# A change to a kernel

A Trainium2 kernel in raw Bass. Each change is traced through the code before it is run; then its result is given, and at the end why.

## The inputs

From the reference program:

~~~python
kernel_name = 'mk_gps_d2_gnn_r64_a6e6fc'
~~~

The reference program's inputs, by name, type and shape:

~~~text
x: float32 [1024, 512]
src: int32 [16384]
dst: int32 [16384]
edge_weight: float32 [16384]
L0_gnn_weight: float32 [512, 512]
L0_mix_ln1_g: float32 [2, 512]
L0_mix_ln1_b: float32 [2, 512]
L0_mix_ln2_g: float32 [2, 512]
L0_mix_ln2_b: float32 [2, 512]
L0_mix_Wq: float32 [2, 512, 512]
L0_mix_bq: float32 [2, 512]
L0_mix_Wk: float32 [2, 512, 512]
L0_mix_bk: float32 [2, 512]
L0_mix_Wv: float32 [2, 512, 512]
L0_mix_bv: float32 [2, 512]
L0_mix_Wo: float32 [2, 512, 512]
L0_mix_bo: float32 [2, 512]
L0_mix_proj: float32 [2, 256, 64]
L0_mix_W1: float32 [2, 512, 2048]
L0_mix_b1: float32 [2, 2048]
L0_mix_W2: float32 [2, 2048, 512]
L0_mix_b2: float32 [2, 512]
L0_ffn_wg: float32 [512, 8]
L0_ffn_bg: float32 [8]
L0_ffn_w1: float32 [8, 512, 1024]
L0_ffn_w3: float32 [8, 512, 1024]
L0_ffn_w2: float32 [8, 1024, 512]
L1_gnn_fc_w: float32 [512, 512]
L1_gnn_fc_b: float32 [512]
L1_gnn_w1_1: float32 [512, 512]
L1_gnn_w2_1: float32 [512, 512]
L1_gnn_b_1: float32 [512]
L1_gnn_w1_2: float32 [512, 512]
L1_gnn_w2_2: float32 [512, 512]
L1_gnn_b_2: float32 [512]
L1_mix_W_v: float32 [512, 512]
L1_mix_W_theta: float32 [512, 512]
L1_ffn_Wa: float32 [3, 160, 160]
L1_ffn_ba: float32 [3, 160]
L1_ffn_Ws: float32 [3, 160, 160]
L1_ffn_bs: float32 [3, 160]
~~~

## The kernel

This version passes the check below. Parts that the changes do not touch are left out, as marked.

~~~python
from contextlib import ExitStack
import math
import numpy as np
import concourse.bass as bass
from concourse import mybir
F32 = mybir.dt.float32
F32R = mybir.dt.float32r
I32 = mybir.dt.int32
U32 = mybir.dt.uint32
ALU = mybir.AluOpType
ACT = mybir.ActivationFunctionType
AX_X = mybir.AxisListType.X
P = 128
N = 1024
D = 512
NT = N // P
NK = D // P
HALF = 512
# ... lines 19 to 24 stand in the diff
MLP = 4
EXPERTS, EF = 8, 1024
FB = EF // D
VISITS = 15
CHUNKS = 23
PAIRS = 8
RING = 4
DEPTH = 2
# ... lines 33 to 37 left out
GE_LO = GE - P
# ... lines 39 to 42 left out
BLK = 2048
SLOTS = 3
# ... lines 45 to 51 left out
def weight_stream():
    order = []
# ... lines 54 to 60 left out
BLOCK_AT = {key: b for b, key in enumerate(STREAM)}
# ... lines 62 to 70 stand in the diff
            stages += [("kd" + s, 8, "AD"), ("qd" + s, 8, "D"), ("eT_a" + s, 4, "D"), ("ctx" + s, 1, "D"), ("csum" + s, 1, "A"),
                       ("o_a" + s, 4, "D"), ("eT_b" + s, 4, "D"), ("o_b" + s, 4, "D")]
        stages += [(f"o_T{l}", 8, "AD"), (f"wo{l}", 8, "D"), (f"y2_T{l}", 8, "AD")]
        for fb in range(MLP):
            stages += [(f"up{l}.{fb}", 8, "A"), (f"down{l}.{fb}", 8, "D")]
    stages += [("gnn", 8, "D"), ("xt_T", 8, "AD"), ("gate", 1, "D"), ("rank", 1, "D"), ("xT0", visit_tiles(0), "AD")]
# ... lines 77 to 80 left out
            stages.append((f"hT{v - 1}", 2 * visit_tiles(v - 1), "AD"))
        stages.append((f"u0.{v}", n, "D"))
        if v:
            stages.append((f"down_e{v - 1}", visit_tiles(v - 1), "A"))
        stages.append((f"g1.{v}", n, "A"))
        if v + 1 < VISITS:
            stages.append((f"xT{v + 1}", visit_tiles(v + 1), "AD"))
        stages.append((f"u1.{v}", n, "D"))
    stages += [(f"hT{VISITS - 1}", 2 * visit_tiles(VISITS - 1), "AD"), (f"down_e{VISITS - 1}", visit_tiles(VISITS - 1), "A")]
# ... lines 90 to 103 left out
    first, who, acts, dones = {}, [], [], []
    for name, count, engines in stages:
        first[name] = len(who)
# ... lines 107 to 111 left out
JOB, WHO, ACTS, DONES = job_plan()
# ... lines 113 to 117 left out
def gps_network(nc, a, out):
# ... lines 119 to 123 left out
    hg_dram = nc.dram_tensor("hg_dram", (N, D), F32, kind="Internal").ap()
    key_dram = nc.dram_tensor("key_dram", (NE,), F32, kind="Internal").ap()
    table_w = nc.dram_tensor("table_w", (TABLE + P, 1), F32, kind="Internal").ap()
    table_c = nc.dram_tensor("table_c", (TABLE + P, 1), F32, kind="Internal").ap()
    slots_x = nc.dram_tensor("slots_x", (CHUNKS * P, D), F32, kind="Internal").ap()
# ... lines 129 to 138 left out
        for fb in range(MLP):
# ... lines 140 to 158 left out
        for fb in range(MLP):
# ... lines 160 to 163 left out
        slot_order += [f"cnt{g}.{q}" for q in range(4)] + [f"gw1.{g}", f"gw2.{g}"]
# ... lines 165 to 171 stand in the diff
    raw_no, split_no, split_count = {}, {}, 0
    for i, b in enumerate(blocks):
        raw_no[b.name] = i
# ... lines 175 to 177 left out
    with ExitStack() as ctx:
        ctx.enter_context(nc.allow_non_contiguous_dma(reason="short parameter vectors laid out as columns"))
        def sem(name):
            return ctx.enter_context(nc.semaphore(name))
        top = [(nc.sbuf_base + 63) // 64 * 64]
        def region(nbytes):
            at = top[0]
            top[0] += (nbytes + 63) // 64 * 64
            assert top[0] <= nc.sbuf_usable_end, (top[0], nc.sbuf_usable_end)
            return at
        def place(name, shape, dtype=F32, at=None):
            size = 4
            for s in shape[1:]:
                size *= s
            return nc.alloc_sbuf_tensor_at(name, shape, dtype, offset=region(size) if at is None else at)
# ... lines 193 to 204 stand in the diff
        h_split = place("h_split", [P, 2, 2, 5, HALF], F32R, at_a + 4 * 12 * HALF)
        at_g = region(4 * NT * D)
# ... lines 207 to 231 stand in the diff
        proj_nat = place("proj_nat", [P, 2, 2, DH])
        proj = place("proj", [P, 2, NBF])
        rowv = place("rowv", [P, 3, D])
        colv = place("colv", [P, DEPTH, 40])
# ... lines 236 to 240 left out
        trash = place("trash", [P, 1])
# ... lines 242 to 251 left out
        wg_raw = place("wg_raw", [P, NK, EXPERTS])
        wg = place("wg", [P, 2, NK, EXPERTS], F32R)
        bg = place("bg", [P, EXPERTS])
# ... lines 255 to 300 left out
        y_T = place("y_T", [2 * GE_LO, N], F32, at_w + 4 * 2 * BLK)
# ... lines 302 to 311 left out
        job_full = sem("job_full")
        job_act = sem("job_act")
        job_done = sem("job_done")
        raw_full = [sem("raw_full0"), sem("raw_full1")]
        squared = sem("squared")
        hidden = sem("hidden")
        qexp_done = sem("qexp_done")
        hi_done = sem("hi_done")
        lo_done = sem("lo_done")
        scaled = sem("scaled")
# ... lines 322 to 327 stand in the diff
        var_ready = sem("var_ready")
        std_ready = sem("std_ready")
        ln_ready = sem("ln_ready")
# ... lines 331 to 333 left out
        hg_stored = sem("hg_stored")
        keys_ready = sem("keys_ready")
        trash_zeroed = sem("trash_zeroed")
# ... lines 337 to 343 stand in the diff
        proj_loaded = sem("proj_loaded")
# ... lines 345 to 351 left out
        slots_zeroed = sem("slots_zeroed")
# ... lines 353 to 374 left out
        ROWS = ["bv0", "bo0", "b20", "bv1", "bo1", "b21", "fc_b", "b_1", "b_2"]
# ... lines 376 to 389 left out
        def _(sp):
# ... lines 391 to 400 left out
            def load(r):
# ... lines 402 to 407 left out
                elif r >= 2 and blocks[r - 2].name in ("deg2", "deg3"):
                    sp.wait_ge(job_full, JOB["deg"] + 1)
                elif r >= 2:
                    free_raw(r)
                if b.name == "hg0":
                    sp.wait_ge(hg_stored, 16 * NT)
                if b.name == "adj0":
                    for s in added:
# ... lines 416 to 429 stand in the diff
                n, at = visit_tiles(v), visit_chunk(v) * P
                sp.dma_start(x_slot[:, v % 2, 0:n, :], slots_x[at:at + n * P, :].rearrange("(t p) d -> p t d", p=P))\
                    .then_inc(x_slot_loaded[v % 2], 16)
            sp.wait_ge(experts_ready, 1)
            for name in ("adj2", "adj3"):
                sp.wait_ge(lo_done, split_no[name] + 1)
            expert = {}
            for b, (v, which, fb) in enumerate(STREAM):
# ... lines 438 to 446 left out
                src = a["L0_ffn_" + which][bass.ds(expert[v], 1)]
                if which == "w2":
                    src = src[:, fb * D:(fb + 1) * D, :].rearrange("o (k p) n -> p (o k) n", p=P)
# ... lines 450 to 463 left out
        def _(pe):
            def bank(n):
                return PS[:, n % BANKS, :]
            def open_job(n):
                if n >= BANKS and "D" in WHO[n - BANKS]:
                    pe.wait_ge(job_done, DONES[n - BANKS])
                elif n >= BANKS:
                    pe.wait_ge(job_act, ACTS[n - BANKS])
# ... lines 472 to 483 left out
            def feature_job(n, act, s, m, c):
                open_job(n)
                for k in range(NK):
                    w = slice(k * D + m * P, k * D + m * P + P)
                    t = slice(k * N + c * HALF, k * N + c * HALF + HALF)
                    mm = split_mm(bank(n), W[:, s, 0, w], W[:, s, 1, w], act[:, 0, t], act[:, 1, t], k == 0, k == NK - 1)
                mm.then_inc(job_full, 1)
# ... lines 491 to 497 left out
            def token_job(n, act, s, t):
                open_job(n)
                token_mms(n, act, s, t).then_inc(job_full, 1)
            def table_job(n, act, s, half):
                open_job(n)
                for r in range(NT):
                    w = slice(r * 256 + half * P, r * 256 + half * P + P)
                    x = slice(r * D, (r + 1) * D)
                    mm = split_mm(bank(n), W[:, s, 0, w], W[:, s, 1, w], act[:, 0, x], act[:, 1, x], r == 0, r == NT - 1)
                mm.then_inc(job_full, 1)
# ... lines 508 to 521 left out
            def all_transposes(stage, src, ready, count):
                for c in range(2):
                    pe.wait_ge(ready, count + c)
                    for j in range(NK):
                        transpose_job(JOB[stage] + 4 * c + j, src, c, j)
            pe.wait_ge(consts, 1)
# ... lines 528 to 535 stand in the diff
            for q in range(3):
# ... lines 537 to 543 stand in the diff
                for i in range(2):
                    mm = pe.transpose(bank(n)[:, i * P:(i + 1) * P], proj_nat[:, i, :, :].rearrange("p a d -> p (a d)"), ident[:, :])
                mm.then_inc(job_full, 1)
                evacuated(f"y_T{l}", 8)
# ... lines 548 to 554 stand in the diff
                    for t in range(NT):
# ... lines 556 to 558 left out
                                           head_sel[:, :], start=True, stop=True)
# ... lines 560 to 566 stand in the diff
                for t in range(NT):
# ... lines 568 to 619 left out
                for c in range(2):
                    evacuated(f"o_b{l}.3", 4)
                    for j in range(NK):
                        transpose_job(JOB[f"o_T{l}"] + 4 * c + j, o_tok, c, j)
# ... lines 624 to 644 stand in the diff
            n = JOB["gate"]
# ... lines 646 to 859 left out
        def _(act):
            def bank(n):
                return PS[:, n % BANKS, :]
            def ask_row(name, after_job):
                if after_job is not None:
                    act.wait_ge(job_done, DONES[after_job])
                act.dma_start(rowv[:, row_at[name] % 3, :], row_src[name].partition_broadcast(P)).then_inc(row_loaded[row_at[name] % 3], 16)
            def split_hi(name):
# ... lines 868 to 873 stand in the diff
                act.activation(W[:, s % SLOTS, 0, :], raw[:, raw_no[name] % 2, :], ACT.Copy).then_inc(hi_done, 1)
# ... lines 875 to 878 left out
            def hi_transposed(stage, op, scale=1.0, bias=0.0):
                for c in range(2):
                    for j in range(NK):
                        n = JOB[stage] + 4 * c + j
                        act.wait_ge(job_full, n + 1)
                        dst = op[:, 0, j * N + c * HALF:j * N + (c + 1) * HALF]
                        if scale is None:
                            act.activation(dst, bank(n), ACT.Identity, scale=bias[0][:, j:j + 1], bias=bias[1][:, j:j + 1])\
                               .then_inc(job_act, 1)
                        else:
                            act.activation(dst, bank(n), ACT.Copy).then_inc(job_act, 1)
            def hi_slot(stage, name):
                s = slot_of[name]
                if s >= SLOTS:
                    act.wait_ge(job_full, slot_last_job[slot_order[s - SLOTS]] + 1)
                for k in range(NK):
                    n = JOB[stage] + k
# ... lines 896 to 925 stand in the diff
                act.activation(proj[DH:P, 1, :], bank(n)[DH:P, 0:NBF], ACT.Copy, scale=NORMALIZER).then_inc(job_act, 1)
                split_hi(f"wk{l}")
                for i, (x, dst) in enumerate((("q", q_T), ("k", k_T))):
                    for j in range(8):
# ... lines 930 to 932 left out
                        act.activation(dst[:, m, c * HALF:(c + 1) * HALF], bank(n), ACT.Identity,
                                       bias=colv[:, l, 8 + 4 * i + m:9 + 4 * i + m]).then_inc(job_act, 1)
# ... lines 935 to 944 left out
                for hp in range(HEADS // 2):
# ... lines 946 to 950 left out
                    def query_exp(t):
                        n = JOB["qd" + s] + t
                        act.wait_ge(job_done, DONES[n])
                        act.activation(G[:, t, :], G[:, t, :], ACT.Exp).then_inc(qexp_done, 1)
# ... lines 955 to 957 left out
                    for h in range(2):
                        act.activation(kd[:, h, :, :], kd[:, h, :, :], ACT.Exp, bias=nkmax[:, h:h + 1]).then_inc(kexp_done, 1)
                    for t in range(4, NT):
                        query_exp(t)
# ... lines 962 to 972 stand in the diff
                        m = fb * 4 + j // 2
                        act.wait_ge(job_full, n + 1)
                        act.activation(G[:, j, :], bank(n), ACT.Gelu, bias=colv[:, l, 24 + m:25 + m]).then_inc(job_act, 1)
# ... lines 976 to 989 left out
            LN1 = 4 * DEPTH + 3
# ... lines 991 to 997 stand in the diff
                split_hi(f"adj{q}")
# ... lines 999 to 1007 left out
            def released(b):
# ... lines 1009 to 1011 left out
                else:
                    stage = f"down_e{v}" if which == "w2" else f"{'g' if which == 'w1' else 'u'}{fb}.{v}"
# ... lines 1014 to 1128 left out
        def _(dve):
            def bank(n):
                return PS[:, n % BANKS, :]
            count = [0]
            def link(ins, loop=0):
                count[0] += 1
                ins.then_inc(dchain, 1)
                dve.wait_ge(dchain, count[0] + loop)
            def layer_norm(i, c, dst):
                for q in range(4):
                    ins = dve.bn_stats(stats[:, q, :], X[:, 4 * c + q, :])
                link(ins)
                for q in range(4):
                    ins = dve.bn_aggr(mv[:, 4 * c + q, :], stats[:, q, :])
                ins.then_inc(var_ready, 1)
                dve.wait_ge(std_ready, i)
                link(dve.reciprocal(rstd[:, 4 * c:4 * c + 4], sd[:, 4 * c:4 * c + 4]))
                for q in range(4):
                    t = 4 * c + q
                    ins = dve.tensor_scalar(dst[:, t, :], X[:, t, :], mv[:, t, 0:1], rstd[:, t:t + 1], ALU.subtract, ALU.mult)
                ins.then_inc(ln_ready, 1)
            def lo_transposed(stage, op, gb=None):
                for c in range(2):
                    for j in range(NK):
                        n = JOB[stage] + 4 * c + j
                        at = slice(j * N + c * HALF, j * N + (c + 1) * HALF)
                        if gb is not None:
                            dve.wait_ge(job_act, ACTS[n])
                            link(dve.tensor_scalar(tmp[:, j % 2, :], bank(n), gb[0][:, j:j + 1], gb[1][:, j:j + 1], ALU.mult, ALU.add))
                            dve.tensor_tensor(op[:, 1, at], tmp[:, j % 2, :], op[:, 0, at].bitcast(F32), ALU.subtract).then_inc(job_done, 1)
                        else:
                            dve.wait_ge(job_act, ACTS[n])
                            dve.tensor_tensor(op[:, 1, at], bank(n), op[:, 0, at].bitcast(F32), ALU.subtract).then_inc(job_done, 1)
            def lo_slot(stage, name):
                s = slot_of[name] % SLOTS
                for k in range(NK):
                    n = JOB[stage] + k
                    at = slice(k * D, (k + 1) * D)
                    dve.wait_ge(job_act, ACTS[n])
                    dve.tensor_tensor(W[:, s, 1, at], bank(n), W[:, s, 0, at].bitcast(F32), ALU.subtract).then_inc(job_done, 1)
# ... lines 1169 to 1190 stand in the diff
            for c in range(2):
# ... lines 1192 to 1197 stand in the diff
            link(ins)
            for i in range(2):
# ... lines 1200 to 1213 stand in the diff
                        at = src[:, j // 2, (j % 2) * HALF:(j % 2 + 1) * HALF]
                        dve.wait_ge(job_act, ACTS[n])
# ... lines 1216 to 1222 stand in the diff
                    if t == 0:
                        dve.wait_ge(job_act, ACTS[JOB[f"dk{l}"]])
# ... lines 1225 to 1228 left out
                for hp in range(HEADS // 2):
# ... lines 1230 to 1272 left out
                    dve.wait_ge(job_act, ACTS[JOB["csum" + s]])
                    for t in range(4):
                        normalise(t)
                    for t in range(4, NT):
# ... lines 1277 to 1283 stand in the diff
                    dve.wait_ge(job_full, n + 1)
                    link(dve.tensor_tensor(X[:, t, :], X[:, t, :], bank(n), ALU.add))
                    dve.tensor_tensor(X[:, t, :], X[:, t, :], rowv[:, row_at[f"bo{l}"] % 3, :], ALU.add).then_inc(job_done, 1)
# ... lines 1287 to 1303 stand in the diff
                        if fb + 1 < MLP:
                            dve.tensor_tensor(X[:, t, :], X[:, t, :], bank(n), ALU.add).then_inc(job_done, 1)
                        else:
                            row_wait(f"b2{l}")
                            link(dve.tensor_tensor(X[:, t, :], X[:, t, :], bank(n), ALU.add))
                            dve.tensor_tensor(X[:, t, :], X[:, t, :], rowv[:, row_at[f"b2{l}"] % 3, :], ALU.add).then_inc(job_done, 1)
# ... lines 1310 to 1317 stand in the diff
                raw_wait(dve, f"x{h}")
                dve.tensor_tensor(X[:, 4 * h:4 * h + 4, :].rearrange("p t n -> p (t n)"),
# ... lines 1320 to 1325 stand in the diff
                n = JOB["gnn"] + t
                dve.wait_ge(job_full, n + 1)
                dve.tensor_tensor(X[:, t, :], X[:, t, :], bank(n), ALU.add).then_inc(job_done, 1)
                if t % 4 == 3:
                    dve.wait_ge(job_done, DONES[n])
# ... lines 1331 to 1335 left out
            sc, ex1, ex2, oh1, oh2, wk = (g8[:, i, :, :] for i in (0, 2, 3, 4, 5, 1))
# ... lines 1337 to 1625 left out
        def _(pool):
            count = [0]
            def link(ins):
                count[0] += 1
                ins.then_inc(pchain, 1)
                pool.wait_ge(pchain, count[0])
            def lo(name):
                r = raw_no[name]
# ... lines 1634 to 1640 stand in the diff
                pool.tensor_tensor(lo_at, raw[:, r % 2, :], hi_at.bitcast(F32), ALU.subtract).then_inc(lo_done, 1)
            link(pool.memset(ident[:, :], 0.0))
            pool.affine_select(out=ident[:, :], in_=ident[:, :], compare_op=ALU.not_equal, fill=1.0, base=0,
                               pattern=[[-1, P]], channel_multiplier=1)
# ... lines 1645 to 1658 left out
            pool.affine_select(out=before_e[:, :, :], in_=ones[:, 0:(EXPERTS + 1) * EXPERTS].rearrange("p (j e) -> p j e", e=EXPERTS),
                               compare_op=ALU.is_gt, fill=0.0, base=0, pattern=[[1, EXPERTS + 1], [-1, EXPERTS]], channel_multiplier=0)
            pool.affine_select(out=upper[:, :], in_=ones[:, :], compare_op=ALU.is_gt, fill=0.0, base=0,
# ... lines 1662 to 1703 stand in the diff
                    c = scattered[0]
                    if c == EC:
# ... lines 1706 to 1751 stand in the diff
            for q in range(4):
                lo(f"adj{q}")
            pool.wait_ge(slots_ready, 1)
            for t in range(NT):
                for c in range(2):
                    pool.indirect_dma_start(out=slots_x, out_offset=bass.IndirectOffsetOnAxis(ap=slot_ix[:, c, t:t + 1].bitcast(U32), axis=0),
                                            in_=G[:, t, :], in_offset=None).then_inc(scattered_x, 16)
# ... lines 1759 to 1770 left out
            def gcn_scale(g, which):
                name = f"gw{which}.{g}"
                beta = float(np.log(1.0 / (g + 1) + 1.0))
                by = 0.1 if which == 2 else 1.0
                r = raw_no[name]
# ... lines 1776 to 1785 stand in the diff
            for tile in (w1_a, w1_r, w2_n):
# ... lines 1787 to 1821 left out
            def rest_split(layer, i):
# ... lines 1823 to 1825 left out
                pool.wait_ge(job_act, ACTS[n])
                if SPLITS[layer, i] > 1:
                    pool.wait_ge(h_split_pool, SPLITS[layer, i] - 1)
                link(pool.tensor_copy(both, full))
# ... lines 1830 to 1836 stand in the diff
    import concourse.bacc as _bacc
# ... lines 1838 to 1849 left out
~~~

## The check

Each version is built for the chip and then run in the instruction-level simulator with its race detector on. The run must end, and the outputs must be finite and agree with the reference within bounds. A version can fail by a data race, a semaphore race, a deadlock, NaN or inf, wrong values, a read of memory that it has not written, or a refusal by the build. The simulator fills memory that was never written with NaN and refuses most reads of bytes that still belong to an earlier tile. The race detector takes semaphore waits and drains, with what follows from them, as order. Queue order serves between TensorE's matmuls and transposes, except in the row-tile case below; on another engine it does not order a compute instruction's write after an earlier compute instruction's read, whatever the distance. It also counts as data races, when nothing orders them, two engines on one PSUM bank and 32-partition quadrant, reads included; two matmuls from different row tiles of one tiling mode into one bank and quadrant; and two Pool instructions in which different Q7 cores both read or both write the same 16 partitions, the cores being counted from each operand's start partition. A wait on an engine's compute instruction covers its earlier compute instructions. Most reads of SBUF or PSUM bytes last written under another tensor's name are refused, padding included.

## Change 1, to the kernel above

~~~diff
--- before.py
+++ after.py
@@ -19,6 +19,8 @@
 NE = 16384
 EC = NE // P
 EB = 4
+EG = 16
+EARLY_BATCHES = 8
 TABLE = N * N
 HEADS, DH, NBF = 8, 64, 256
 VW = DH + 1
@@ -62,9 +64,12 @@
 ON_DVE = [b < 3 or b % 3 == 0 for b in range(len(STREAM))]
 LO_COUNT = [sum(1 for c in range(b + 1) if ON_DVE[c] == ON_DVE[b]) for b in range(len(STREAM))]
 def job_plan():
-    stages = [("xn_T", 8, "AD"), ("gnn_w_T", 4, "AD"), ("hg", 8, "A"), ("edge_T", 1, "D")]
+    stages = [("xn_T", 8, "AD"), ("gnn_w_T", 4, "AD"), ("par_T", 1, "D"), ("hg", 4, "A"), ("y_T0", 8, "AD"), ("hg_late", 4, "A"),
+              ("edge_T", 1, "D")]
     for l in range(DEPTH):
-        stages += [(f"y_T{l}", 8, "AD"), (f"proj{l}", 1, "A"), (f"q{l}", 8, "A"), (f"dq{l}", 1, "A"), (f"k{l}", 8, "A"),
+        if l:
+            stages.append((f"y_T{l}", 8, "AD"))
+        stages += [(f"proj{l}", 1, "A"), (f"q{l}", 8, "A"), (f"dq{l}", 1, "A"), (f"k{l}", 8, "A"),
                    (f"dk{l}", 1, "A"), (f"v{l}", 8, "D"), (f"vsum{l}", 1, "A")]
         for hp in range(HEADS // 2):
             s = f"{l}.{hp}"
@@ -165,7 +170,7 @@
     slot_of = {name: i for i, name in enumerate(slot_order)}
     slot_last_job = {b.name: b.last_job for b in blocks}
     slot_last_job["kv"] = JOB["xkv"] + 7
-    slot_last_job["gnn_w"] = JOB["hg"] + 7
+    slot_last_job["gnn_w"] = JOB["hg_late"] + 3
     slot_last_job["l1_wv"] = JOB["xwv"] + 7
     slot_last_job["l1_wth"] = JOB["theta"] + 7
     slot_last_job["l1_fc"] = JOB["h"] + 7
@@ -193,12 +198,12 @@
         X = place("X", [P, NT, D])
         at_a = region(2 * 4 * 4096)
         op_a = place("op_a", [P, 2, 4096], F32R, at_a)
-        kd = place("kd", [P, 2, NT, NBF], F32, at_a)
-        o_tok = place("o_tok", [P, NT, D], F32, at_a + 4 * 4096)
         at_b = region(2 * 4 * 4096)
         op_b = place("op_b", [P, 2, 4096], F32R, at_b)
-        q_T = place("q_T", [P, NK, N], F32, at_b)
-        k_T = place("k_T", [P, NK, N], F32, at_b + 4 * 4096)
+        kd = place("kd", [P, 2, NT, NBF], F32, at_b)
+        o_tok = place("o_tok", [P, NT, D], F32, at_b + 4 * 4096)
+        q_T = place("q_T", [P, NK, N], F32, at_a)
+        k_T = place("k_T", [P, NK, N], F32, at_a + 4 * 4096)
         xwv = place("xwv", [P, NT, D], F32, at_b)
         theta = place("theta", [P, NT, D], F32, at_b + 4 * 4096)
         h_full = place("h_full", [P, 2, 2, 3, HALF], F32, at_a)
@@ -207,25 +212,28 @@
         G = place("G", [P, NT, D], F32, at_g)
         at_w = region(4 * SLOTS * 2 * BLK)
         W = place("W", [P, SLOTS, 2, BLK], F32R, at_w)
+        hg = place("hg", [P, NT, D], F32, at_w + 4 * 2 * 2 * BLK)
         raw = place("raw", [P, 2, BLK])
         at_v = region(4 * NT * HEADS * VW)
         V = place("V", [P, NT, HEADS, VW], F32, at_v)
         zero = place("zero", [P, 4096], F32, at_v)
-        key_row = place("key_row", [P, EB, P], F32, at_v)
-        w_row = place("w_row", [P, EB, P], F32, at_v + 2048)
-        same = place("same", [P, EB, P], F32, at_v + 4096)
-        picked = place("picked", [P, EB, P], F32, at_v + 6144)
-        edge_int = place("edge_int", [P, 2, P], I32, at_v + 8192)
-        edge_f = place("edge_f", [P, 5, P], F32, at_v + 10240)
+        key_row = place("key_row", [P, 2, EB, P], F32, at_v)
+        w_row = place("w_row", [P, 2, EB, P], F32, at_v + 4096)
+        picked = place("picked", [P, 2, EB, P], F32, at_v + 8192)
         at_e = region(4 * 4 * 4 * P)
         E_T = place("E_T", [P, 4, 4, P], F32, at_e)
         tmp = place("tmp", [P, 2, D], F32, at_e)
+        col_rows = place("col_rows", [2 * 40, P], F32, at_e)
+        edge_int = place("edge_int", [P, 2, P], I32, at_e + 4096)
+        edge_f = place("edge_f", [P, 5, P], F32, at_e + 5120)
         keycols = place("keycols", [P, 3, P])
         edge_ix = place("edge_ix", [P, 2, P], I32)
         edge_add = place("edge_add", [P, 2, P])
-        batch = place("batch", [P, 4, EB])
+        batch = place("batch", [P, 3, EG])
         ident = place("ident", [P, P])
-        lower = place("lower", [P, P])
+        at_o = region(4 * P)
+        order = place("order", [P, P], F32, at_o)
+        scaled_ident = place("scaled_ident", [P, P], F32, at_o)
         ones = place("ones", [P, P])
         eps_ones = place("eps_ones", [P, P])
         head_sel = place("head_sel", [P, 2])
@@ -322,6 +330,7 @@
         raw_added = sem("raw_added")
         x_loaded = sem("x_loaded")
         params_loaded = sem("params_loaded")
+        gate_loaded = sem("gate_loaded")
         nibble_loaded = sem("nibble_loaded")
         row_loaded = [sem(f"row_loaded{i}") for i in range(3)]
         consts = sem("consts")
@@ -337,7 +346,7 @@
         key_stored = sem("key_stored")
         edge_loaded = sem("edge_loaded")
         zeroed = sem("zeroed")
-        edge_row = sem("edge_row")
+        edge_row = [sem("edge_row0"), sem("edge_row1")]
         edge_row_free = sem("edge_row_free")
         edge_ready = sem("edge_ready")
         added = [sem("added_w"), sem("added_c")]
@@ -416,14 +425,33 @@
                         sp.wait_ge(s, 16 * EC)
                 n = b.source.shape[1]
                 sp.dma_start(raw[:, r % 2, :].rearrange("p (k n) -> p k n", k=n), b.source).then_inc(raw_full[r % 2], 16)
+            def edge_rows(b):
+                if b == 0:
+                    sp.wait_ge(zeroed, 64)
+                    sp.wait_ge(key_stored, 16)
+                if b == EARLY_BATCHES:
+                    sp.wait_ge(job_full, JOB["o_T0"])
+                if b >= 2:
+                    sp.wait_ge(edge_row_free, b - 1)
+                at = slice(b * EB * P, (b + 1) * EB * P)
+                sp.dma_start(key_row[:, b % 2, :, :].rearrange("p c j -> p (c j)"), key_dram[at].partition_broadcast(P))\
+                    .then_inc(edge_row[b % 2], 16)
+                sp.dma_start(w_row[:, b % 2, :, :].rearrange("p c j -> p (c j)"), a["edge_weight"][at].partition_broadcast(P))\
+                    .then_inc(edge_row[b % 2], 16)
             first_l1 = raw_no["deg0"]
             store_at = raw_no["gnn_w"] + 3
             for r in range(first_l1):
                 load(r)
                 if r == store_at:
                     for t in range(NT):
-                        sp.wait_ge(job_act, ACTS[JOB["hg"] + t])
-                        sp.dma_start(hg_dram[t * P:(t + 1) * P, :], G[:, t, :]).then_inc(hg_stored, 16)
+                        sp.wait_ge(job_act, ACTS[JOB["hg"] + t if t < 4 else JOB["hg_late"] + t - 4])
+                        sp.dma_start(hg_dram[t * P:(t + 1) * P, :], hg[:, t, :]).then_inc(hg_stored, 16)
+                    for b in range(EARLY_BATCHES):
+                        edge_rows(b)
+                for fb in range(MLP):
+                    if r == raw_no[f"down0.{fb}"] + 2:
+                        for b in range(EARLY_BATCHES + 6 * fb, EARLY_BATCHES + 6 * fb + 6):
+                            edge_rows(b)
             def load_x_slots(v):
                 if v >= 2:
                     sp.wait_ge(job_full, JOB[f"xT{v - 2}"] + visit_tiles(v - 2))
@@ -528,8 +556,15 @@
             all_transposes("xn_T", X, ln_ready, 1)
             weight_transpose("gnn_w_T", "gnn_w")
             evacuated("gnn_w_T", 4)
-            for t in range(NT):
+            n = JOB["par_T"]
+            pe.wait_ge(params_loaded, 16 * PARAMS_MIX)
+            open_job(n)
+            pe.transpose(bank(n)[:, 0:2 * 40], col_rows[:, :], ident[0:2 * 40, 0:2 * 40]).then_inc(job_full, 1)
+            for t in range(4):
                 token_job(JOB["hg"] + t, op_a, slot_of["gnn_w"] % SLOTS, t)
+            all_transposes("y_T0", G, ln_ready, 3)
+            for t in range(4, NT):
+                token_job(JOB["hg_late"] + t - 4, op_a, slot_of["gnn_w"] % SLOTS, t)
             pe.wait_ge(keys_ready, 1)
             n = JOB["edge_T"]
             open_job(n)
@@ -537,7 +572,8 @@
                 mm = pe.transpose(bank(n)[:, q * P:(q + 1) * P], edge_f[:, 2 + q, :], ident[:, :])
             mm.then_inc(job_full, 1)
             for l in range(DEPTH):
-                all_transposes(f"y_T{l}", G, ln_ready, 3 + 4 * l)
+                if l:
+                    all_transposes(f"y_T{l}", G, ln_ready, 3 + 4 * l)
                 n = JOB[f"proj{l}"]
                 pe.wait_ge(proj_loaded, 64 * (l + 1))
                 open_job(n)
@@ -548,7 +584,7 @@
                 for i, (x, w) in enumerate((("q", "wq"), ("k", "wk"))):
                     w_wait(f"{w}{l}")
                     for j in range(8):
-                        feature_job(JOB[f"{x}{l}"] + j, op_a, slot_of[f"{w}{l}"] % SLOTS, j // 2, j % 2)
+                        feature_job(JOB[f"{x}{l}"] + j, op_b, slot_of[f"{w}{l}"] % SLOTS, j // 2, j % 2)
                     n = JOB[f"d{x}{l}"]
                     pe.wait_ge(squared, 16 * l + 8 * i + 8)
                     open_job(n)
@@ -560,7 +596,7 @@
                     mm.then_inc(job_full, 1)
                 w_wait(f"wv{l}")
                 for t in range(NT):
-                    token_job(JOB[f"v{l}"] + t, op_a, slot_of[f"wv{l}"] % SLOTS, t)
+                    token_job(JOB[f"v{l}"] + t, op_b, slot_of[f"wv{l}"] % SLOTS, t)
                 n = JOB[f"vsum{l}"]
                 evacuated(f"v{l}", 8)
                 open_job(n)
@@ -624,21 +660,21 @@
                 evacuated(f"o_T{l}", 8)
                 w_wait(f"wo{l}")
                 for t in range(NT):
-                    token_job(JOB[f"wo{l}"] + t, op_b, slot_of[f"wo{l}"] % SLOTS, t)
+                    token_job(JOB[f"wo{l}"] + t, op_a, slot_of[f"wo{l}"] % SLOTS, t)
                 all_transposes(f"y2_T{l}", G, ln_ready, 5 + 4 * l)
                 evacuated(f"y2_T{l}", 8)
                 for fb in range(MLP):
                     w_wait(f"up{l}.{fb}")
                     for j in range(8):
-                        feature_job(JOB[f"up{l}.{fb}"] + j, op_a, slot_of[f"up{l}.{fb}"] % SLOTS, j // 2, j % 2)
+                        feature_job(JOB[f"up{l}.{fb}"] + j, op_b, slot_of[f"up{l}.{fb}"] % SLOTS, j // 2, j % 2)
                     w_wait(f"down{l}.{fb}")
                     pe.wait_ge(hidden, 8 * (MLP * l + fb) + 8)
                     for t in range(NT):
-                        token_job(JOB[f"down{l}.{fb}"] + t, op_b, slot_of[f"down{l}.{fb}"] % SLOTS, t)
+                        token_job(JOB[f"down{l}.{fb}"] + t, op_a, slot_of[f"down{l}.{fb}"] % SLOTS, t)
             pe.wait_ge(lo_done, split_no["hg1"] + 1)
             for t in range(NT):
                 w_wait(f"adj{t // 2}")
-                table_job(JOB["gnn"] + t, op_a, slot_of[f"adj{t // 2}"] % SLOTS, t % 2)
+                table_job(JOB["gnn"] + t, op_b, slot_of[f"adj{t // 2}"] % SLOTS, t % 2)
             all_transposes("xt_T", G, ln_ready, 4 * DEPTH + 3)
             evacuated("xt_T", 8)
             pe.wait_ge(wg_ready, 1)
@@ -868,6 +904,8 @@
                 s = slot_of[name]
                 if s >= SLOTS:
                     act.wait_ge(job_full, slot_last_job[slot_order[s - SLOTS]] + 1)
+                if name == "wk0":
+                    act.wait_ge(hg_stored, 16 * NT)
                 if name.startswith("gw"):
                     act.wait_ge(scaled, 2 * int(name[4]) + int(name[2]))
                 raw_wait(act, name)
@@ -896,30 +934,32 @@
                     act.wait_ge(job_full, n + 1)
                     act.activation(W[:, s % SLOTS, 0, k * D:(k + 1) * D], bank(n), ACT.Copy).then_inc(job_act, 1)
             for l in range(DEPTH):
-                at = 0
+                at = 40 * l
                 for name, cols in (("ln1_g", 4), ("ln1_b", 4), ("bq", 4), ("bk", 4), ("ln2_g", 4), ("ln2_b", 4), ("b1", 16)):
-                    act.dma_start(colv[:, l, at:at + cols], a["L0_mix_" + name][l].rearrange("(j p) -> p j", p=P))\
+                    act.dma_start(col_rows[at:at + cols, :], a["L0_mix_" + name][l].rearrange("(j p) -> j p", p=P))\
                         .then_inc(params_loaded, 16)
                     at += cols
-            act.dma_start(wg_raw[:, :, :], a["L0_ffn_wg"].rearrange("(k p) e -> p k e", p=P)).then_inc(params_loaded, 16)
-            act.dma_start(bg[:, :], a["L0_ffn_bg"].partition_broadcast(P)).then_inc(params_loaded, 16)
-            for i in range(3):
-                ask_row(ROWS[i], None)
-            act.wait_ge(params_loaded, 16 * PARAMS_MIX)
             act.wait_ge(consts, 1)
             for c in range(2):
                 ln_sqrt(1 + c, c)
             hi_transposed("xn_T", op_a)
             hi_slot("gnn_w_T", "gnn_w")
-            split_hi("wq0")
-            for t in range(NT):
-                n = JOB["hg"] + t
-                act.wait_ge(job_full, n + 1)
-                act.activation(G[:, t, :], bank(n), ACT.Copy).then_inc(job_act, 1)
+            for i in range(3):
+                ask_row(ROWS[i], None)
             for c in range(2):
                 ln_sqrt(3 + c, c)
+            def hg_out(stage, first):
+                for t in range(first, first + 4):
+                    n = JOB[stage] + t - first
+                    act.wait_ge(job_full, n + 1)
+                    act.activation(hg[:, t, :], bank(n), ACT.Copy).then_inc(job_act, 1)
+            hg_out("hg", 0)
+            act.wait_ge(job_done, DONES[JOB["par_T"]])
             for l in range(DEPTH):
-                hi_transposed(f"y_T{l}", op_a, None, (colv[:, l, 0:4], colv[:, l, 4:8]))
+                hi_transposed(f"y_T{l}", op_b, None, (colv[:, l, 0:4], colv[:, l, 4:8]))
+                if l == 0:
+                    split_hi("wq0")
+                    hg_out("hg_late", 4)
                 n = JOB[f"proj{l}"]
                 act.wait_ge(job_full, n + 1)
                 act.activation(proj[0:DH, 0, :], bank(n)[0:DH, 0:NBF], ACT.Copy, scale=NORMALIZER)
@@ -962,11 +1002,11 @@
                     n = JOB["csum" + s]
                     act.wait_ge(job_full, n + 1)
                     act.activation(csum[:, :, :].rearrange("p h d -> p (h d)"), bank(n)[:, 0:2 * VW], ACT.Copy).then_inc(job_act, 1)
-                hi_transposed(f"o_T{l}", op_b)
+                hi_transposed(f"o_T{l}", op_a)
                 split_hi(f"down{l}.0")
                 ln_sqrt(5 + 4 * l, 0)
                 ln_sqrt(6 + 4 * l, 1)
-                hi_transposed(f"y2_T{l}", op_a, None, (colv[:, l, 16:20], colv[:, l, 20:24]))
+                hi_transposed(f"y2_T{l}", op_b, None, (colv[:, l, 16:20], colv[:, l, 20:24]))
                 for fb in range(MLP):
                     for j in range(8):
                         n = JOB[f"up{l}.{fb}"] + j
@@ -991,7 +1031,7 @@
             for h in range(2):
                 act.wait_ge(job_full, JOB["up1.3"] + 8)
                 raw_wait(act, f"hg{h}")
-                act.activation(op_a[:, 0, h * BLK:(h + 1) * BLK], raw[:, raw_no[f"hg{h}"] % 2, :], ACT.Copy).then_inc(hi_done, 1)
+                act.activation(op_b[:, 0, h * BLK:(h + 1) * BLK], raw[:, raw_no[f"hg{h}"] % 2, :], ACT.Copy).then_inc(hi_done, 1)
             for i in range(3):
                 ask_row(ROWS[6 + i], JOB["down1.3"] + 7)
             for q in range(3):
@@ -1169,22 +1209,26 @@
             def row_wait(name):
                 dve.wait_ge(row_loaded[row_at[name] % 3], 16 * (row_at[name] // 3 + 1))
             def edge_batch(b):
-                cs = slice(b * EB, (b + 1) * EB)
-                dve.wait_ge(edge_row, 32 * (b + 1))
-                link(dve.tensor_tensor(same[:, :, :], key_row[:, :, :], keycols[:, 0, cs].unsqueeze(2).to_broadcast([P, EB, P]),
-                                       ALU.is_equal))
-                link(dve.tensor_tensor(picked[:, :, :], same[:, :, :], w_row[:, :, :], ALU.mult))
-                dve.tensor_reduce(edge_add[:, 0, cs], picked[:, :, :], AX_X, ALU.add).then_inc(edge_row_free, 1)
-                link(dve.tensor_reduce(edge_add[:, 1, cs], same[:, :, :], AX_X, ALU.add))
-                link(dve.tensor_tensor(picked[:, :, :], same[:, :, :], lower[:, :].unsqueeze(1).to_broadcast([P, EB, P]), ALU.mult))
-                link(dve.tensor_reduce(batch[:, 0, :], picked[:, :, :], AX_X, ALU.add))
-                link(dve.tensor_scalar(batch[:, 1, :], batch[:, 0, :], 0.0, None, ALU.is_equal))
+                dve.wait_ge(edge_row[b % 2], 32 * (b // 2 + 1))
+                for q in range(EB):
+                    mine = keycols[:, 0, b * EB + q:b * EB + q + 1]
+                    dve.scalar_tensor_tensor(out=picked[:, 0, q, :], in0=key_row[:, b % 2, q, :], scalar=mine, in1=w_row[:, b % 2, q, :],
+                                             op0=ALU.is_equal, op1=ALU.mult)
+                    ins = dve.scalar_tensor_tensor(out=picked[:, 1, q, :], in0=key_row[:, b % 2, q, :], scalar=mine, in1=order[:, :],
+                                                   op0=ALU.is_equal, op1=ALU.mult)
+                ins.then_inc(edge_row_free, 1)
+                dve.wait_ge(edge_row_free, b + 1)
+                link(dve.tensor_reduce(edge_add[:, :, b * EB:(b + 1) * EB], picked[:, :, :, :], AX_X, ALU.add))
+                if b % (EG // EB) < EG // EB - 1:
+                    return
+                cs = slice((b + 1) * EB - EG, (b + 1) * EB)
+                link(dve.tensor_scalar(batch[:, 0, :], edge_add[:, 1, cs], 2.0 * P, None, ALU.is_lt))
                 for i in range(2):
-                    ins = dve.scalar_tensor_tensor(out=batch[:, 2 + i, :], in0=keycols[:, i, cs], scalar=trash[:, :],
-                                                   in1=batch[:, 1, :], op0=ALU.subtract, op1=ALU.mult)
+                    ins = dve.scalar_tensor_tensor(out=batch[:, 1 + i, :], in0=keycols[:, i, cs], scalar=trash[:, :],
+                                                   in1=batch[:, 0, :], op0=ALU.subtract, op1=ALU.mult)
                 link(ins)
                 for i in range(2):
-                    ins = dve.tensor_scalar(edge_ix[:, i, cs], batch[:, 2 + i, :], trash[:, :], None, ALU.add)
+                    ins = dve.tensor_scalar(edge_ix[:, i, cs], batch[:, 1 + i, :], trash[:, :], None, ALU.add)
                 ins.then_inc(edge_ready, 1)
             dve.wait_ge(consts, 1)
             dve.wait_ge(x_loaded, 16 * NT)
@@ -1192,6 +1236,11 @@
                 layer_norm(1 + c, c, X)
             lo_transposed("xn_T", op_a)
             lo_slot("gnn_w_T", "gnn_w")
+            n = JOB["par_T"]
+            dve.wait_ge(job_full, n + 1)
+            dve.tensor_copy(colv[:, :, :].rearrange("p l c -> p (l c)"), bank(n)[:, 0:2 * 40]).then_inc(job_done, 1)
+            for c in range(2):
+                layer_norm(3 + c, c, G)
             dve.wait_ge(edge_loaded, 16 * 3)
             for i in range(2):
                 ins = dve.tensor_copy(edge_f[:, i, :], edge_int[:, i, :])
@@ -1200,14 +1249,13 @@
                 ins = dve.scalar_tensor_tensor(out=edge_f[:, 2 + i, :], in0=edge_f[:, 1 - i, :], scalar=float(N),
                                                in1=edge_f[:, i, :], op0=ALU.mult, op1=ALU.add)
             ins.then_inc(keys_ready, 1)
-            n = JOB["edge_T"]
-            dve.wait_ge(job_full, n + 1)
-            dve.tensor_copy(keycols[:, :, :].rearrange("p a c -> p (a c)"), bank(n)[:, 0:3 * P]).then_inc(job_done, 1)
-            dve.wait_ge(hg_stored, 16 * NT)
-            for c in range(2):
-                layer_norm(3 + c, c, G)
+            dve.wait_ge(job_done, DONES[JOB["par_T"]])
             for l in range(DEPTH):
-                lo_transposed(f"y_T{l}", op_a, (colv[:, l, 0:4], colv[:, l, 4:8]))
+                lo_transposed(f"y_T{l}", op_b, (colv[:, l, 0:4], colv[:, l, 4:8]))
+                if l == 0:
+                    n = JOB["edge_T"]
+                    dve.wait_ge(job_full, n + 1)
+                    dve.tensor_copy(keycols[:, :, :].rearrange("p a c -> p (a c)"), bank(n)[:, 0:3 * P]).then_inc(job_done, 1)
                 for i, (x, src) in enumerate((("q", q_T), ("k", k_T))):
                     for j in range(8):
                         n = JOB[f"{x}{l}"] + j
@@ -1216,7 +1264,11 @@
                         if i == 1 and j == 0:
                             dve.wait_ge(job_full, JOB[f"dq{l}"] + 1)
                         dve.tensor_tensor(G[:, j, :], at, at, ALU.mult).then_inc(squared, 1)
+                        if l == 0 and j % 2:
+                            edge_batch(4 * i + j // 2)
                 row_wait(f"bv{l}")
+                if l == 0:
+                    dve.wait_ge(key_stored, 16)
                 for t in range(NT):
                     n = JOB[f"v{l}"] + t
                     dve.wait_ge(job_full, n + 1)
@@ -1277,7 +1329,7 @@
                         e_t(t)
                     for t in range(4, NT):
                         normalise(t)
-                lo_transposed(f"o_T{l}", op_b)
+                lo_transposed(f"o_T{l}", op_a)
                 row_wait(f"bo{l}")
                 for t in range(NT):
                     n = JOB[f"wo{l}"] + t
@@ -1287,17 +1339,17 @@
                     if t % 4 == 3:
                         dve.wait_ge(job_done, DONES[n])
                         layer_norm(5 + 4 * l + t // 4, t // 4, G)
-                lo_transposed(f"y2_T{l}", op_a, (colv[:, l, 16:20], colv[:, l, 20:24]))
+                lo_transposed(f"y2_T{l}", op_b, (colv[:, l, 16:20], colv[:, l, 20:24]))
                 for fb in range(MLP):
                     for j in range(8):
                         n = JOB[f"up{l}.{fb}"] + j
                         m, c = j // 2, j % 2
                         at = slice(m * N + c * HALF, m * N + (c + 1) * HALF)
                         dve.wait_ge(job_act, ACTS[n])
-                        link(dve.tensor_copy(op_b[:, 0, at], G[:, j, :]))
-                        dve.tensor_tensor(op_b[:, 1, at], G[:, j, :], op_b[:, 0, at].bitcast(F32), ALU.subtract).then_inc(hidden, 1)
-                        if l == 0 and j % 2:
-                            edge_batch(8 * fb + j // 2)
+                        link(dve.tensor_copy(op_a[:, 0, at], G[:, j, :]))
+                        dve.tensor_tensor(op_a[:, 1, at], G[:, j, :], op_a[:, 0, at].bitcast(F32), ALU.subtract).then_inc(hidden, 1)
+                        if l == 0 and j % 2 and j < 7:
+                            edge_batch(EARLY_BATCHES + 6 * fb + j // 2)
                     for t in range(NT):
                         n = JOB[f"down{l}.{fb}"] + t
                         dve.wait_ge(job_full, n + 1)
@@ -1310,8 +1362,8 @@
                             if l + 1 < DEPTH and t % 4 == 3:
                                 dve.wait_ge(job_done, DONES[n])
                                 layer_norm(7 + 4 * l + t // 4, t // 4, G)
-                        if l == 0 and t % 2:
-                            edge_batch(8 * fb + 4 + t // 2)
+                        if l == 0 and t % 2 and t < 7:
+                            edge_batch(EARLY_BATCHES + 6 * fb + 3 + t // 2)
             LN1 = 4 * DEPTH + 3
             dve.wait_ge(job_done, DONES[JOB["down1.3"] + 7])
             for h in range(2):
@@ -1320,6 +1372,7 @@
                                   X[:, 4 * h:4 * h + 4, :].rearrange("p t n -> p (t n)"),
                                   raw[:, raw_no[f"x{h}"] % 2, :], ALU.add).then_inc(raw_added, 1)
             dve.wait_ge(raw_added, 2)
+            dve.wait_ge(gate_loaded, 32)
             link(dve.tensor_copy(wg[:, 0, :, :], wg_raw[:, :, :]))
             dve.tensor_tensor(wg[:, 1, :, :], wg_raw[:, :, :], wg[:, 0, :, :].bitcast(F32), ALU.subtract).then_inc(wg_ready, 1)
             for t in range(NT):
@@ -1634,7 +1687,7 @@
                 pool.wait_ge(hi_done, split_no[name] + 1)
                 if name.startswith("hg"):
                     h = int(name[2])
-                    hi_at, lo_at = (op_a[:, i, h * BLK:(h + 1) * BLK] for i in range(2))
+                    hi_at, lo_at = (op_b[:, i, h * BLK:(h + 1) * BLK] for i in range(2))
                 else:
                     s = slot_of[name] % SLOTS
                     hi_at, lo_at = W[:, s, 0, :], W[:, s, 1, :]
@@ -1662,42 +1715,32 @@
                                pattern=[[1, P]], channel_multiplier=-1)
             link(pool.memset(proj[:, :, :], 0.0))
             link(pool.memset(zero[:, :], 0.0))
-            pool.affine_select(out=lower[:, :], in_=ones[:, :], compare_op=ALU.is_gt, fill=0.0, base=0,
-                               pattern=[[-1, P]], channel_multiplier=1).then_inc(consts, 1)
+            pool.affine_select(out=order[:, :], in_=ones[:, :], compare_op=ALU.is_ge, fill=2.0 * P, base=0,
+                               pattern=[[1, P]], channel_multiplier=-1).then_inc(consts, 1)
+            pool.dma_start(bg[:, :], a["L0_ffn_bg"].partition_broadcast(P)).then_inc(gate_loaded, 16)
+            for i, name in enumerate(("src", "dst")):
+                pool.dma_start(edge_int[:, i, :], a[name].rearrange("(c p) -> c p", p=P)).then_inc(edge_loaded, 16)
+            pool.dma_start(edge_f[:, 4, :], a["edge_weight"].rearrange("(c p) -> c p", p=P)).then_inc(edge_loaded, 16)
+            for i in range(2):
+                for h in range(2):
+                    pool.dma_start(proj_nat[:, i, h, :], a["L0_mix_proj"][0][i * P:(i + 1) * P, :]).then_inc(proj_loaded, 16)
+            pool.wait_ge(raw_full[0], 16)
+            pool.wait_ge(raw_full[1], 16)
             for tb in (table_w, table_c):
                 for h in range(2):
                     pool.dma_start(tb[h * (TABLE // 2):(h + 1) * (TABLE // 2), :].rearrange("(p n) o -> p (n o)", p=P), zero[:, :])\
                         .then_inc(zeroed, 16)
             for tb in (table_w, table_c):
                 pool.dma_start(tb[TABLE:TABLE + P, :], zero[:, 0:1]).then_inc(trash_zeroed, 16)
-            pool.wait_ge(zeroed, 64)
-            pool.wait_ge(trash_zeroed, 32)
-            for i, tb in enumerate((table_w, table_c)):
-                n = CHUNKS * P // 2
-                pool.dma_start(slots_x[i * n:(i + 1) * n, :].rearrange("(a b) d -> a (b d)", a=P // 2),
-                               tb[0:n * D, :].rearrange("(a b) o -> a (b o)", a=P // 2)).then_inc(slots_zeroed, 16)
-            for i, name in enumerate(("src", "dst")):
-                pool.dma_start(edge_int[:, i, :], a[name].rearrange("(c p) -> c p", p=P)).then_inc(edge_loaded, 16)
-            pool.dma_start(edge_f[:, 4, :], a["edge_weight"].rearrange("(c p) -> c p", p=P)).then_inc(edge_loaded, 16)
             pool.wait_ge(keys_ready, 1)
             pool.dma_start(key_dram.rearrange("(c p) -> c p", p=P), edge_f[:, 2, :]).then_inc(key_stored, 16)
+            pool.dma_start(wg_raw[:, :, :], a["L0_ffn_wg"].rearrange("(k p) e -> p k e", p=P)).then_inc(gate_loaded, 16)
             def projection(l):
                 if l:
                     pool.wait_ge(job_full, JOB[f"proj{l - 1}"] + 1)
                 for i in range(2):
                     for h in range(2):
                         pool.dma_start(proj_nat[:, i, h, :], a["L0_mix_proj"][l][i * P:(i + 1) * P, :]).then_inc(proj_loaded, 16)
-            def edge_rows(b):
-                if b == 0:
-                    pool.wait_ge(key_stored, 16)
-                    pool.wait_ge(job_full, JOB["o_T0"])
-                else:
-                    pool.wait_ge(edge_row_free, b)
-                    pool.wait_ge(edge_ready, b)
-                at = slice(b * EB * P, (b + 1) * EB * P)
-                pool.dma_start(key_row[:, :, :].rearrange("p c j -> p (c j)"), key_dram[at].partition_broadcast(P)).then_inc(edge_row, 16)
-                pool.dma_start(w_row[:, :, :].rearrange("p c j -> p (c j)"), a["edge_weight"][at].partition_broadcast(P))\
-                    .then_inc(edge_row, 16)
             scattered = [0]
             def scatter(n):
                 for _ in range(n):
@@ -1706,46 +1749,39 @@
                         return
                     if c == 0:
                         pool.wait_ge(slots_zeroed, 32)
-                    if c % EB == 0:
-                        pool.wait_ge(edge_ready, c // EB + 1)
+                    if c % EG == 0:
+                        pool.wait_ge(edge_ready, c // EG + 1)
                     for i, tb in enumerate((table_w, table_c)):
                         if c:
                             pool.wait_ge(added[i], 16 * c)
                         pool.indirect_dma_start(out=tb, out_offset=bass.IndirectOffsetOnAxis(ap=edge_ix[:, i, c:c + 1].bitcast(U32), axis=0),
                                                 in_=edge_add[:, i, c:c + 1], in_offset=None, compute_op=ALU.add).then_inc(added[i], 16)
                     scattered[0] += 1
-            projection(0)
             for l in range(DEPTH):
                 for name in ("wq", "wk", "wv", "wo"):
                     lo(f"{name}{l}")
-                    if l:
+                    if name == "wk" and l == 0:
+                        pool.wait_ge(zeroed, 64)
+                        pool.wait_ge(trash_zeroed, 32)
+                        for i, tb in enumerate((table_w, table_c)):
+                            n = CHUNKS * P // 2
+                            pool.dma_start(slots_x[i * n:(i + 1) * n, :].rearrange("(a b) d -> a (b d)", a=P // 2),
+                                           tb[0:n * D, :].rearrange("(a b) o -> a (b o)", a=P // 2)).then_inc(slots_zeroed, 16)
+                    if l and name != "wq":
                         scatter(5)
                 lo(f"up{l}.0")
                 for hp in range(HEADS // 2):
                     pool.wait_ge(kmax_ready, 4 * l + hp + 1)
                     pool.partition_all_reduce(kmaxp[:, 1, :], kmaxp[:, 0, :], P, bass.bass_isa.ReduceOp.max).then_inc(kmax_all, 1)
-                    if l:
-                        scatter(8)
+                    scatter(7)
                 lo(f"down{l}.0")
                 if l + 1 < DEPTH:
                     projection(l + 1)
                 for fb in range(MLP):
-                    nb = 8 * fb
-                    if l == 0:
-                        for b in range(nb, nb + 4):
-                            edge_rows(b)
-                    else:
-                        scatter(5)
-                    if fb + 1 < MLP:
-                        lo(f"up{l}.{fb + 1}")
-                    if l == 0:
-                        for b in range(nb + 4, nb + 8):
-                            edge_rows(b)
-                        scatter(6)
-                    else:
-                        scatter(5)
-                    if fb + 1 < MLP:
-                        lo(f"down{l}.{fb + 1}")
+                    for name in ("up", "down"):
+                        if fb + 1 < MLP:
+                            lo(f"{name}{l}.{fb + 1}")
+                        scatter(4)
             scatter(EC)
             for h in range(2):
                 lo(f"hg{h}")
@@ -1776,10 +1812,10 @@
                 rb = raw[:, r % 2, :]
                 raw_wait(pool, name)
                 link(pool.tensor_scalar(rb, rb, beta * by, 1.0, ALU.mult, ALU.mult))
-                link(pool.tensor_scalar(lower[:, :], ident[:, :], (1.0 - beta) * by, 1.0, ALU.mult, ALU.mult))
+                link(pool.tensor_scalar(scaled_ident[:, :], ident[:, :], (1.0 - beta) * by, 1.0, ALU.mult, ALU.mult))
                 for k in range(NK):
                     at = slice(k * D + k * P, k * D + (k + 1) * P)
-                    ins = pool.tensor_tensor(raw[:, r % 2, at], raw[:, r % 2, at], lower[:, :], ALU.add)
+                    ins = pool.tensor_tensor(raw[:, r % 2, at], raw[:, r % 2, at], scaled_ident[:, :], ALU.add)
                 ins.then_inc(scaled, 1)
             lo_wait(pool, len(STREAM) - 3)
             lo_wait(pool, len(STREAM) - 2)
@@ -1830,7 +1866,7 @@
                 pool.tensor_tensor(both[low, :], full[low, :], both[low, :].bitcast(F32), ALU.subtract).then_inc(h_split_pool, 1)
             for layer, i in SPLIT_ORDER:
                 rest_split(layer, i)
-PARAMS_MIX = 7 * DEPTH + 2
+PARAMS_MIX = 7 * DEPTH
 PARAMS_NIBBLE = 2 * 25
 def kernel(**inputs):
     import numpy as _np
~~~

### Trace

1. Hunks in order.
 - Constants: `EG`, `EARLY_BATCHES`.
 - Job plan: `par_T` new, `hg` split into `hg` and `hg_late`, `y_T0` moved before `edge_T`; `slot_last_job["gnn_w"]` follows.
 - Layout: `kd`, `o_tok` go to `at_b` and `q_T`, `k_T` to `at_a`. `hg` goes over the third slot of `W`; `key_row`, `w_row`, `picked` are doubled over `at_v`. `col_rows`, `edge_int`, `edge_f` go over `at_e`; `order` and `scaled_ident` share bytes.
 - Semaphores: `gate_loaded`, two `edge_row`.
 - SP: `edge_rows` moves here and `hg` is stored from its own tile.
 - PE: new order, `par_T` transpose, `op_a`/`op_b` swapped.
 - ACT: row-form parameter loads, `hg_out`, a `hg_stored` wait before `wk0`.
 - DVE: new `edge_batch`, `par_T` copy, later `edge_T` copy, eight early batches.
 - Pool: `order`, gate loads, zeroing DMAs without immediate waits, scatters by 16.
 - `PARAMS_MIX` is 14.

2. Job order. PE runs xn_T, gnn_w_T, par_T, hg(4), y_T0, hg_late(4), edge_T, proj0. The plan lists the same. The "A" increments on ACT run xn_T, gnn_w_T, `hg_out("hg", 0)`, y_T0, `hg_out("hg_late", 4)`, proj0. The "D" increments on DVE run xn_T, gnn_w_T, par_T, y_T0, edge_T. Both match, so the ACTS and DONES values keep their meaning.

3. Parameters. Per layer, 4*6 + 16 = 40 rows; two layers fill 80 rows of `col_rows`. Seven DMAs per layer give 14, and PE waits `16 * PARAMS_MIX` = 224. The transpose output is [128, 80], and `ident[0:80, 0:80]` fits. ACT and DVE both wait `DONES[JOB["par_T"]]` before using `colv`. `tmp` overwrites `col_rows` only after DVE waited on par_T's `job_full`. Closed.

4. `hg` over `W`. One slot is 2*2048*4 = 16384 bytes, and `hg` is 8*512*4 = 16384. The `wk0` split waits `hg_stored` 128, and Pool's low half waits `hi_done`. SP issues the stores after loading block gnn_w+3, before any edge row, so `wk0` is not held by the edge rows. Closed on the printed lines, if `wk0` is third in the slot order, whose start is left out.

5. Operand swap. `q_T` overwrites `op_a` after `job_full` of q0, later in PE order than hg_late. `kd` takes `op_b` after v0, its last reader. ACT waits `job_full` up1.3+8 before putting `hg` blocks into `op_b`. Closed.

6. Batch count and values. Early batches are `4 * i + j // 2` = 0..7. Each fb then does 8+6fb+{0,1,2} in up and +{3,4,5} in down; the last is 8+18+5 = 31, so 32 batches of 4 make 128 chunks. `order` keeps 1 where j >= p and is 256 elsewhere. A first occurrence sums to its count, at most 128, which is below 256; any earlier match gives at least 257 and goes to trash. Column 1 of `edge_add` is therefore the right count where it matters.

7. Row buffers. Batch b reuses parity b%2 after `edge_row_free` b-1, which batch b-2 supplies. `edge_row[b % 2]` then holds 32*(b//2+1). No increment of batch b+2 can arrive before batch b's wait is over. No semaphore race.

8. Could SP, Pool and DVE block each other? `edge_rows(7)` needs six freed batches, the sixth in the k0 loop at j = 3; `wk0` and `wv0` are already loaded. Pool scatters 28 in the layer 0 hp loop, needing `edge_ready` 2, which batch 7 gives before v0. Scatter 32 needs `edge_ready` 3, from batch 11 in down0.0; of Pool's low halves its row loads need that of down0.0, which Pool has done. At fb = 2, scatter 48 needs batch 15, in up0.1. No cycle appears.

9. `zero` and `key_row` both start at `at_v`. The reads of `zero` are four DMAs on `zeroed` and two on `trash_zeroed`: `pool.dma_start(tb[TABLE:TABLE + P, :], zero[:, 0:1])`. SP's first `key_row` load waits `zeroed` 64 and `key_stored` 16 only. Is the trash read over? `key_stored` belongs to a later Pool DMA that waits only `keys_ready`. The Pool wait on `trash_zeroed` 32 stands after `lo("wk0")`, and SP reaches `edge_rows(0)` without passing it. The Trainium skill's DMA page says that nothing orders DMAs across the engines and that the completion semaphore is the order an author has. So the write of `key_row[:, 0, 0, :]` is unordered with the read of `zero[:, 0:1]`, unless the left-out opening lines of SP hold a wait.

10. Who orders `keycols` before its first read? DVE writes it with `dve.tensor_copy(keycols..., bank(n)[:, 0:3 * P]).then_inc(job_done, 1)`, without `link`. The q loop follows directly. At j = 0 it waits `job_act` of q0.0 and squares; at j = 1 it waits, squares and calls `edge_batch(0)`, which reads `keycols[:, 0, 0]` as a per-partition scalar.

11. Does any wait in between lead back to that copy?
 - `job_act` of q0.1 comes from job edge_T+3, whose `open_job` waits on edge_T-5. The bank of edge_T is reopened only at edge_T+8, which is q j = 6, after batches 0 to 2 have begun.
 - `evacuated("y_T0", 8)` covers work before edge_T.
 - `edge_row[0]` comes from SP, whose waits on `zeroed`, `key_stored` and ACT's hg jobs do not follow the copy.
 - `squared` is waited on by PE at 8, later.
 - The first `link` in `edge_batch(0)` is at the reduce, after the scalar reads.

 The copy and the read of `keycols` are thus unordered. The vector page of the Trainium skill warns that a Vector engine read after write needs a semaphore, the pipeline drain not being enough. Before the change, `layer_norm` with its links stood between the copy and all batches; moving the copy removed that cover.

12. Rest. `edge_f` is released before `E_T` by the edge_T job and the added DVE wait on `key_stored`. `wg_raw` and `bg` are covered by `gate_loaded` 32. The reuse of `picked` is covered by the link on the reduce. New Vector operands all start at partition 0.

13. Ranking. The missing wait between the `keycols` copy and `edge_batch(0)` holds on every schedule and rests on printed lines. The `trash_zeroed` gap is a second fault of the same kind. Counts and values agree and no cycle was found, so the forecast is a data race report.

Verdict before the run: it fails with a data race (chance of passing: 14 in 100).

### Result

The version failed with a data race.

~~~text
RaceCondition: Single-core race (core 0)
READ(keycols_74) without proper synchronization with prior op WRITE(keycols_74) which is DVE instruction #86, but this READ is only synchronized with DVE instructions through #85.
Prior Instruction I-11599 : DVE TensorCopy wait:S[job_full]>=30 out=[dt.float32@keycols_74_set:[[384, 128], [1, 384]]] in=[dt.float32@PS_set+2560:[[4096, 128], [1, 384]]]  update:S[job_done]++1
Current Instruction I-11605 : DVE TensorScalarPtr wait:S[edge_row0]>=32 out=[dt.float32@picked_68_set:[[1024, 128], [1, 128]]] in=[dt.float32@key_row_66_set:[[1024, 128], [1, 128]], dt.float32@keycols_74_set:[[384, 128], [1, 1]], dt.float32@w_row_67_set:[[1024, 128], [1, 128]]] op0=AluOpType.is_equal reverse0=False op1=AluOpType.mult reverse1=False apply_transpose=False is_tensor_scalar_addr=False is_scalar_tensor_tensor=True is_tensor_tensor_scan=False negate_second_output=False 
~~~

## Trying a fix

Steps 10 and 11 found it: I-11599, DVE instruction #86, is the `keycols` copy; I-11605, holding only `edge_row0` at 32, reads its first column in `edge_batch(0)`, synchronized through #85. A wait at the copy covers every batch. Step 9's unreported `trash_zeroed` gap gets a wait too.

~~~diff
--- before.py
+++ after.py
@@ -430,4 +430,5 @@
                     sp.wait_ge(zeroed, 64)
                     sp.wait_ge(key_stored, 16)
+                    sp.wait_ge(trash_zeroed, 32)
                 if b == EARLY_BATCHES:
                     sp.wait_ge(job_full, JOB["o_T0"])
@@ -1257,4 +1258,5 @@
                     dve.wait_ge(job_full, n + 1)
                     dve.tensor_copy(keycols[:, :, :].rearrange("p a c -> p (a c)"), bank(n)[:, 0:3 * P]).then_inc(job_done, 1)
+                    dve.wait_ge(job_done, DONES[n])
                 for i, (x, src) in enumerate((("q", q_T), ("k", k_T))):
                     for j in range(8):
~~~

`DONES[n]` counts the copy's own increment, so DVE passes only once `keycols` is written, before any batch. Pool issues both trash DMAs ahead of its `keys_ready` wait, so SP's extra wait on 32 closes no cycle. No count or buffer changes. What remains is a fault that the first one hid, in the later batches, the scatters or the swapped operands, where some ordering rests on left-out lines. Chance of passing: 77 in 100.

The patched version passed the check.

The patched version passed, so the reported race is gone and no further fault showed in the check; it was not run on a chip. The wait after the `keycols` copy cures the fault. The `trash_zeroed` wait is not proven necessary. It is likely more order than needed. The early batches stay.

## Why change 1 failed

The deciding rule is the check's: on the Vector engine queue order is no order for this read, only a wait or a drain, or what follows from them. Before the change, the linked `layer_norm` calls between the copy and all batches supplied it.

On a chip harm is unlikely (not run): the vector page measured stale scalars only between consecutive operations and says one intervening DVE operation removes them. Two squares stand here.

The trace in hindsight. Steps 10 and 11 decided it: they named the copy, the scalar read in `edge_batch(0)`, and the reopening of the bank at edge_T+8. The message confirms the copy and the read; the reopening rests on the job plan. Step 13 says too much: it calls the `trash_zeroed` gap a second fault outright, where step 9 had left it open. Step 11 cited the page's warning but omitted its remark that one intervening DVE operation removes the stale read.

Step 9 also passed over an order. Within one ring a later packet's write comes after an earlier packet's read, and Pool issues the `key_stored` DMA after both trash DMAs. Where they share rings, `key_stored` likely covers the read of `zero[:, 0:1]` already; a left-out SP wait may too. The reported read had waited for the first row loads, and the message names no race on `zero`. The patched version waits there all the same, so its pass does not settle whether that gap was a fault. Steps 4 and 8 rest on left-out slot and load orders.

To carry over. When a copy is moved closer to its same-engine readers, name the wait or drain that now covers its completion. A signal that only another engine waits on later does not order a Vector read after the Vector write, unless a wait on the Vector engine before the read leads back to it.
